# A change to a kernel

A Trainium2 kernel in Tile for eight cores. Each change is traced through the code before it is run; then its result is given, and at the end why.

## The inputs

From the reference program:

~~~python
kernel_name = 'mk_flamingo_gated_d2_seqx_r4_7fe27d'
~~~

The reference program's inputs, by name, type and shape, before any split over the cores:

~~~text
x: bfloat16 [32, 100, 256]
ctx_1024: bfloat16 [32, 361, 256]
g_xattn: bfloat16 [2]
g_ffn: bfloat16 [2]
L0_xattn_Q_weight: bfloat16 [256, 256]
L0_xattn_K_weight: bfloat16 [256, 256]
L0_xattn_V_weight: bfloat16 [256, 256]
L0_xattn_Q_A: bfloat16 [16, 256]
L0_xattn_Q_B: bfloat16 [256, 16]
L0_xattn_K_A: bfloat16 [16, 256]
L0_xattn_K_B: bfloat16 [256, 16]
L0_xattn_V_A: bfloat16 [16, 256]
L0_xattn_V_B: bfloat16 [256, 16]
L0_xattn_O_weight: bfloat16 [256, 256]
L0_ffn_gate_w: bfloat16 [8, 256]
L0_ffn_gate_b: bfloat16 [8]
L0_ffn_w1: bfloat16 [8, 1024, 256]
L0_ffn_b1: bfloat16 [8, 1024]
L0_ffn_w2: bfloat16 [8, 256, 1024]
L0_ffn_b2: bfloat16 [8, 256]
L1_ffn_w1: bfloat16 [1024, 256]
L1_ffn_b1: bfloat16 [1024]
L1_ffn_w2: bfloat16 [256, 1024]
L1_ffn_b2: bfloat16 [256]
L1_ffn_gamma: bfloat16 [256]
L1_ffn_beta: bfloat16 [256]
~~~

## The kernel

This version passes the check below. Parts that the changes do not touch are left out, as marked.

~~~python
from contextlib import ExitStack
from concourse import mybir
import concourse.bass as bass
ET = mybir.EngineType
ALU = mybir.AluOpType
AF = mybir.ActivationFunctionType
AX = mybir.AxisListType
BF = mybir.dt.bfloat16
F16 = mybir.dt.float16
F32 = mybir.dt.float32
I32 = mybir.dt.int32
U32 = mybir.dt.uint32
CORES = ("core_a", "core_b", "hbm")
GROUPS = [list(range(8))]
T = 100
NB = 4
NT = T * NB
D = 256
H = 1024
NE = 8
KS = [(0, 128), (128, 128), (256, 105)]
SK = 361
EPS = 1e-5
RND = 1536.0
def input_shard_spec():
    return {
        "x": (CORES, None, None),
        "ctx_1024": (CORES, None, None),
        "L0_ffn_w1": (CORES, None, None),
        "L0_ffn_w2": (CORES, None, None),
        "L1_ffn_w1": (CORES, None),
        "L1_ffn_w2": (None, CORES),
    }
def kernel(tc, ins, outs):
    nc = tc.nc
    V, S, G, PE = nc.vector, nc.scalar, nc.gpsimd, nc.tensor
    with tc.sbuf_pool(name="sb", bufs=1) as sb, tc.sbuf_pool(name="wk", bufs=4) as wk:
# ... lines 38 to 44 left out
        def tpsum(dt):
            n = 512 if dt == F32 else 1024
            return pT.tile([128, n], dt, name="tp", tag="tp")
        def mpsum():
            return pM.tile([128, 512], F32, name="mm", tag="mm")
        def apsum():
            return pA.tile([128, 512], F32, name="ac", tag="ac")
        order = ExitStack()
        order.enter_context(tc.manual_schedule(engines={ET.PE, ET.Pool, ET.DVE, ET.Activation}))
        onesb = sb.tile([128, 128], BF, name="onesb")
        V.memset(onesb[:], 1.0)
        idb = sb.tile([128, 128], BF, name="idb")
        G.affine_select(out=idb[:], in_=onesb[:], compare_op=ALU.is_equal, fill=0.0, base=0, pattern=[[1, 128]], channel_multiplier=-1)
        cen = sb.tile([128, 2, D + 1], BF, name="cen")
# ... lines 59 to 62 left out
        negh = sb.tile([128, 4], F32, name="negh")
        V.memset(negh[:], -0.5)
        onesf = sb.tile([128, 128], F32, name="onesf")
        V.memset(onesf[:], 1.0)
        cs = sb.tile([128, 33], F32, name="cs")
        V.memset(cs[:, 0:1], -200.0)
        xs = sb.tile([128, 2, 2 * NT], BF, name="xs")
        yTs = [sb.tile([128, 2, NT], BF, name=f"yT{i}") for i in range(3)]
        b1r = sb.tile([128, H], BF, name="b1r")
        hmT = [sb.tile([128, T], BF, name=f"hmT{i}") for i in range(3)]
        ld = nc.sync.dma_start
        xb = sb.tile([T, NB, D], BF, name="xb")
        w1n = ea.tile([128, 8, D], BF, name="w1n")
        w2n = ea.tile([128, 2, H], BF, name="w2n")
        w1s = ea.tile([128, D], BF, name="w1s")
        w2s = ea.tile([128, 2, 128], BF, name="w2s")
        cb = sb.tile([128, NB, 3, D], BF, name="cb")
        gts = sb.tile([128, 4], BF, name="gts")
        gw = sb.tile([8, D], BF, name="gw")
        gb = sb.tile([128, 8], BF, name="gb")
        b1n = sb.tile([8, H], BF, name="b1n")
        b2n = sb.tile([8, D], BF, name="b2n")
        gaB = sb.tile([128, D], BF, name="gaB")
        beB = sb.tile([128, D], BF, name="beB")
        b2B = sb.tile([128, D], BF, name="b2B")
        wqkvo, lA, lB, lBT = {}, {}, {}, {}
        for n in "QKV":
            lA[n] = ea.tile([128, D], BF, name="lA" + n)
            lBT[n] = ea.tile([128, D], BF, name="lBT" + n)
            V.memset(lA[n][:], 0.0)
            V.memset(lBT[n][:], 0.0)
        for n in "QKV":
            lB[n] = ea.tile([128, 2, 16], BF, name="lB" + n)
        def load_w(n):
            wqkvo[n] = ea.tile([128, 2, D], BF, name="w" + n)
            ld(out=wqkvo[n][:], in_=ins[f"L0_xattn_{n}_weight"].rearrange("(k p) e -> p k e", p=128))
        def load_lw(n):
            ld(out=lB[n][:], in_=ins[f"L0_xattn_{n}_B"].rearrange("(k p) r -> p k r", p=128))
            load_w(n)
            ld(out=lA[n][0:16, :], in_=ins[f"L0_xattn_{n}_A"][:, :])
# ... lines 103 to 127 left out
        G.dma_start(out=cb[0:105, :, 2], in_=ins["ctx_1024"][:, 256:361].rearrange("b p e -> p b e"))
        for b in range(2, NB):
            G.dma_start(out=cb[:, b, 0:2], in_=ins["ctx_1024"][b, 0:256].rearrange("(k p) e -> p k e", p=128))
        def warm(n, pool=None):
            ps = (pool or apsum)()
            for _ in range(n):
                PE.matmul(ps[:, 0:128], onesb[:], onesb[:], start=True, stop=True)
        warm(24)
        wsend = ea.tile([128, 4, 1024], BF, name="wsend")
        wall = [sb.tile([128, 8, 1024], BF, name=f"wall{i}") for i in range(4)]
        asend = sb.tile([128, 2], F32, name="asend")
        aall = sb.tile([128, 8, 2], F32, name="aall")
        lsend = ea.tile([128, 512], BF, name="lsend")
        lw = sb.tile([128, 8, 512], BF, name="lw")
        mine = sb.tile([T, NB, D], BF, name="mine")
        coll = ExitStack()
        cc = coll.enter_context(tc.collective(replica_groups=GROUPS, shared_outs=[w[:] for w in wall] + [aall[:], lw[:]], sems=6))
        def send(dst, src, i):
            return cc.remote_dma_broadcast_einops(dst, src, remote_sem=cc.sems[i], repeat="R p f -> S p R f")
        xT = ea.tile([128, 2, NT], BF, name="xT")
        st = sb.tile([T, NB, 6], F32, name="bnst")
        mv0 = sb.tile([T, NB, 2], F32, name="mv0")
        r0 = sb.tile([T, NB], F32, name="r0")
        incs = [None] * 4
        def x_t(k):
            ps = tpsum(BF)
            for b in range(NB):
                PE.transpose(ps[:, b * T:(b + 1) * T], xb[:, b, k * 128:(k + 1) * 128], idb[0:T, 0:T])
            S.copy(xT[:, k], ps[:, 0:NT])
        def w1_part(half, cp):
            ps = tpsum(BF)
            for k in range(2):
                for i in range(4):
                    PE.transpose(ps[:, (k * 4 + i) * 128:(k * 4 + i + 1) * 128], w1n[:, half * 4 + i, k * 128:(k + 1) * 128], idb[:])
            cp(wsend[:, half], ps[:])
        def w2_part(dt_, cp):
            ps = tpsum(BF)
            for ht in range(8):
                PE.transpose(ps[:, ht * 128:(ht + 1) * 128], w2n[:, dt_, ht * 128:(ht + 1) * 128], idb[:])
            cp(wsend[:, 2 + dt_], ps[:])
        def send_w(i):
            incs[i] = send(wall[i][:], wsend[:, i], i)
        wc, lm = {}, {}
        def lora_t(n):
            ps = tpsum(BF)
            for k in range(2):
                PE.transpose(ps[0:16, k * 128:(k + 1) * 128], lB[n][:, k], idb[:])
            S.copy(lBT[n][0:16, :], ps[0:16, 0:256])
        def lora_m(n, add=True):
            lm[n] = mpsum()
            for k in range(2):
                if add:
                    PE.matmul(lm[n][:, k * 256:(k + 1) * 256], idb[:], wqkvo[n][:, k], start=True, stop=False)
                PE.matmul(lm[n][:, k * 256:(k + 1) * 256], lBT[n][:, k * 128:(k + 1) * 128], lA[n][:, :], start=not add, stop=True)
            wc[n] = ea.tile([128, 2, D], BF, name="wc" + n)
        rsB = ea.tile([128, 2, 128], BF, name="rsB")
        def lora_q():
            m = lm["Q"]
            rs = wk.tile([128, 2], F32, name="rs")
            for k in range(2):
                V.scalar_tensor_tensor(out=wc["Q"][:, k], in0=m[:, k * 256:(k + 1) * 256], scalar=1.0, in1=wqkvo["Q"][:, k], op0=ALU.mult, op1=ALU.add, accum_out=rs[:, k:k + 1])
            for k in range(2):
                V.tensor_scalar(rsB[:, k], onesb[:], rs[:, k:k + 1], -1.0 / D, ALU.mult, ALU.mult)
        def lora_kv(n):
            S.copy(wc[n][:].rearrange("p k e -> p (k e)"), lm[n][:])
        def prod(dst, l, r, extra=None):
            m = mpsum()
            for e in range(2):
                for f in range(2):
                    PE.matmul(m[:, e * 256:(e + 1) * 256], l[:, f, e * 128:(e + 1) * 128], r[:, f], start=(f == 0), stop=(f == 1 and extra is None))
                for f in range(2 if extra is not None else 0):
                    PE.matmul(m[:, e * 256:(e + 1) * 256], extra[:, f], r[:, f], start=False, stop=(f == 1))
            S.copy(dst[:].rearrange("p k e -> p (k e)"), m[:])
        cT = [ea.tile([128, 2, SK], BF, name=f"cT{b}") for b in range(NB)]
        def ctx_t(b, cp):
            ps = tpsum(BF)
            for e in range(2):
                for kt, (k0, kn) in enumerate(KS):
                    PE.transpose(ps[:, e * 512 + k0:e * 512 + k0 + kn], cb[0:kn, b, kt, e * 128:(e + 1) * 128], idb[0:kn, 0:kn])
            cp(cT[b][:], ps[:].rearrange("p (e k) -> p e k", e=2)[:, :, 0:SK])
        Mw = ea.tile([128, 2, D], BF, name="Mw")
        qm = ea.tile([128, 2, NT], BF, name="qm")
        r16 = sb.tile([T, NB], F32, name="r16")
        r16n = sb.tile([T, NB], F32, name="r16n")
        tg = sb.tile([128, 4], F32, name="tg")
        ss = sb.tile([T, NB], F32, name="ss")
        at = [ea.tile([T, SK], BF, name=f"at{b}") for b in range(NB)]
        sm = {}
        def qm_k(k, cp):
            m = mpsum()
            for e in range(2):
                PE.matmul(m[:, 0:NT], Mw[:, e, k * 128:(k + 1) * 128], xT[:, e], start=(e == 0), stop=(e == 1))
            cp(qm[:, k], m[:, 0:NT])
        def score(b):
            m = mpsum()
            for e in range(2):
                PE.matmul(m[0:T, 0:SK], qm[:, e, b * T:(b + 1) * T], cT[b][:, e], start=(e == 0), stop=(e == 1))
            mx = wk.tile([T, 1], F32, name="mx")
            V.tensor_reduce(mx[:], m[0:T, 0:SK], AX.X, ALU.max)
            V.tensor_tensor(mx[:], mx[:], r16n[:, b:b + 1], ALU.mult)
            S.activation(at[b][:], m[0:T, 0:SK], AF.Exp, bias=mx[:], scale=r16[:, b:b + 1], accum_out=ss[:, b:b + 1])
        def norm(b):
            sc = wk.tile([T, 1], F32, name="sc")
            V.reciprocal(sc[:], ss[:, b:b + 1])
            V.tensor_scalar(at[b][:], at[b][:], sc[:], tg[0:T, 0:1], ALU.mult, ALU.mult)
        def split(src, shape, name):
            hl = ea.tile([shape[0], 2] + shape[1:], BF, name=name)
            V.tensor_copy(hl[:, 0], src)
            V.tensor_tensor(hl[:, 1], src, hl[:, 0], ALU.subtract)
            return hl
        def gproj(l, r, name):
            m = mpsum()
            for f in range(2):
                for i in range(2):
                    for d in range(2):
                        PE.matmul(m[:, f * 8:(f + 1) * 8], l[:, d, f * 128:(f + 1) * 128], r[:, i, d], start=(i == 0 and d == 0), stop=(i == 1 and d == 1))
            return split(m[:, 0:16].rearrange("p (f e) -> p f e", f=2), [128, 2, 8], name)
        lora_t("Q")
        warm(5)
        lora_m("Q", add=False)
        lora_t("K")
        warm(3)
        lora_m("K")
        lora_q()
        lora_kv("K")
        x_t(0)
        x_t(1)
        warm(4)
        for b in range(NB):
            V.bn_stats(st[:, b], xb[:, b])
        prod(Mw, wc["Q"], wc["K"], rsB)
        for b in range(NB):
            V.bn_aggr(mv0[:, b], st[:, b])
        G.tensor_scalar(r16[:], mv0[:, :, 1], float(D), D * EPS, ALU.mult, ALU.add)
        G.tensor_tensor(r16[:], r16[:], negh[0:T, :], ALU.pow)
        ctx_t(0, V.tensor_copy)
        ctx_t(1, V.tensor_copy)
        V.tensor_reduce(asend[:, 0:1], w1s[:], AX.X, ALU.add, apply_absolute_value=True)
        ctx_t(2, S.copy)
        S.activation(tg[:], gts[:], AF.Tanh)
        qm_k(0, S.copy)
        qm_k(1, V.tensor_copy)
        V.tensor_reduce(asend[:, 1:2], w2s[:].rearrange("p a b -> p (a b)"), AX.X, ALU.add, apply_absolute_value=True)
        ctx_t(3, S.copy)
        w1_part(0, V.tensor_copy)
        V.tensor_scalar(r16n[:], r16[:], -1.0, None, ALU.mult)
        lora_t("V")
        ps = tpsum(BF)
        for k in range(2):
            for f in range(2):
                PE.transpose(ps[:, (k * 2 + f) * 128:(k * 2 + f + 1) * 128], wqkvo["O"][:, f, k * 128:(k + 1) * 128], idb[:])
        woT = ea.tile([128, 2, D], BF, name="woT")
        S.copy(woT[:].rearrange("p k e -> p (k e)"), ps[:, 0:512])
        gwc = ea.tile([8, D], F32, name="gwc")
        gws = sb.tile([8, 1], F32, name="gws")
        gwh = ea.tile([8, 2, D], BF, name="gwh")
        gT = ea.tile([128, 2, 2, 8], BF, name="gT")
# ... lines 285 to 293 left out
        idh = sb.tile([128, 128], F16, name="idh")
        G.tensor_copy(idh[:], idb[:])
        triu = sb.tile([128, 128], BF, name="triu")
        G.affine_select(out=triu[:], in_=onesb[:], compare_op=ALU.is_gt, fill=0.0, base=0, pattern=[[1, 128]], channel_multiplier=-1)
        iot8 = sb.tile([128, 8], F32, name="iot8")
        G.iota(iot8[:], [[1, 8]], base=0, channel_multiplier=0, allow_small_or_imprecise_dtypes=True)
        iotp = sb.tile([128, NT], BF, name="iotp")
        G.iota(iotp[:], [[1, NT]], base=-200, channel_multiplier=0, allow_small_or_imprecise_dtypes=True)
        hold = sb.tile([1, 8], F32, name="hold")
        G.tensor_scalar(hold[:], gb[0:1, :], 1.0, None, ALU.mult)
# ... lines 304 to 309 left out
        x1 = sb.tile([T, NB, D], BF, name="x1")
        xc = sb.tile([T, NB, D + 1], BF, name="xc")
        s1 = sb.tile([T, NB], F32, name="s1")
        q1 = sb.tile([T, NB], F32, name="q1")
        nm1 = sb.tile([T, NB], F32, name="nm1")
        aT, ac = {}, {}
        def attn_a(b):
            ps = tpsum(BF)
            for kt, (k0, kn) in enumerate(KS):
                PE.transpose(ps[0:kn, kt * T:(kt + 1) * T], at[b][:, k0:k0 + kn], idb[0:T, 0:T])
            aT[b] = wk.tile([128, 3, T], BF, name="aT")
            V.tensor_copy(aT[b][:, 0:2].rearrange("p a b -> p (a b)"), ps[:, 0:2 * T])
            V.tensor_copy(aT[b][0:105, 2], ps[0:105, 2 * T:3 * T])
        def attn_b(b):
            m = mpsum()
            for e in range(2):
                for kt, (k0, kn) in enumerate(KS):
                    PE.matmul(m[:, e * T:(e + 1) * T], cb[0:kn, b, kt, e * 128:(e + 1) * 128], aT[b][0:kn, kt], start=(kt == 0), stop=(kt == 2))
            ac[b] = wk.tile([128, 2, T], BF, name="ac_")
            S.copy(ac[b][:].rearrange("p a b -> p (a b)"), m[:, 0:2 * T])
        def att_l(b):
            n = 0
            for l, r in ((xT[:, :, b * T:(b + 1) * T], gT), (ac[b][:], ng)):
                for e in range(2):
                    PE.matmul(lgp[0:T, b * 16:(b + 1) * 16].rearrange("p (i e) -> p i e", i=2), l[:, e], r[:, :, e], start=(n == 0), stop=(n == 3))
                    n += 1
        attn_a(0)
        norm(2)
        warm(4)
        attn_a(1)
        attn_b(0)
        norm(3)
        w1_part(1, V.tensor_copy)
        send_w(1)
        ps = tpsum(BF)
        for i in range(2):
            for k in range(2):
                PE.transpose(ps[:, (i * 2 + k) * 8:(i * 2 + k + 1) * 8], gwh[:, i, k * 128:(k + 1) * 128], idb[0:8, 0:8])
        V.tensor_copy(gT[:].rearrange("p i k e -> p (i k e)"), ps[:, 0:32])
        Nw = ea.tile([128, 2, D], BF, name="Nw")
# ... lines 350 to 354 left out
        def attn_c(b):
            m = mpsum()
            for e in range(2):
                PE.matmul(m[0:T, 0:D], ac[b][:, e], Nw[:, e], start=(e == 0), stop=(e == 1))
            V.scalar_tensor_tensor(out=x1[:, b], in0=m[0:T, 0:D], scalar=1.0, in1=xb[:, b], op0=ALU.mult, op1=ALU.add, accum_out=s1[:, b:b + 1])
            V.tensor_scalar(nm1[:, b:b + 1], s1[:, b:b + 1], -1.0 / D, None, ALU.mult)
        def attn_q(b):
            jk = wk.tile([T, D], BF, name="jk", bufs=2)
            S.activation(jk[:], x1[:, b], AF.Square, bias=nm1[:, b:b + 1], accum_out=q1[:, b:b + 1])
        mab = sb.tile([128, 2], F32, name="mab")
        sw = sb.tile([128, 2], F32, name="sw")
        qk = sb.tile([128, 2], F32, name="qk")
        asum = sb.tile([128, 2], F32, name="asum")
        qw = ea.tile([128, 2, D], BF, name="qw")
        l1 = {}
        def l1_a():
            cc.wait_inc(cc.sems[4], inc_a, acquire=[aall[:]])
            V.tensor_reduce(asum[:], aall[:].rearrange("p r c -> p c r"), AX.X, ALU.add)
            l1["m"] = apsum()
            PE.matmul(l1["m"][:, 0:2], onesf[:], asum[:], start=True, stop=True)
        def l1_b1():
            V.tensor_scalar(mab[:], l1["m"][:, 0:2], 1.0 / (H * D), EPS, ALU.mult, ALU.max)
            V.reciprocal(sw[:], mab[:])
            V.tensor_scalar(qk[:], mab[:], tg[:, 3:4], None, ALU.mult)
        def l1_b2():
            V.tensor_scalar(qw[:, 0], w1s[:], sw[:, 0:1], 192.0, ALU.mult, ALU.add)
            V.tensor_scalar(qw[:, 1], w2s[:].rearrange("p a b -> p (a b)"), sw[:, 1:2], 192.0, ALU.mult, ALU.add)
            V.tensor_scalar(qw[:], qw[:], 191.0, 193.0, ALU.max, ALU.min)
        def l1_c():
            ps = pY.tile([128, 1024], BF, name="my", tag="my")
            for i in range(4):
                PE.transpose(ps[:, i * 128:(i + 1) * 128], qw[:, i // 2, (i % 2) * 128:(i % 2 + 1) * 128], idb[:])
            V.tensor_scalar(lsend[:], ps[:, 0:512], 192.0, None, ALU.subtract)
        l1_a()
# ... lines 389 to 393 left out
        attn_q(0)
        warm(4)
        attn_c(1)
        w2_part(0, S.copy)
        send_w(2)
        attn_q(1)
        attn_b(3)
        attn_c(2)
        attn_q(2)
        warm(4)
        attn_c(3)
        attn_q(3)
        for b in range(NB):
            att_l(b)
        r1 = sb.tile([T, NB], F32, name="r1")
        lg = sb.tile([T, NB, 8], F32, name="lg")
        lg4 = lgp[0:T, 0:64].rearrange("p (b i e) -> p b i e", b=NB, i=2)
        m8 = sb.tile([T, NB, 8], F32, name="m8")
        i8 = sb.tile([T, NB, 8], U32, name="i8")
        tg1 = sb.tile([128, 1], F32, name="tg1")
        Gm = sb.tile([128, NB, 2, D], BF, name="Gm")
        def gate_a(lo, hi):
            G.tensor_scalar(r1[:, lo:hi], q1[:, lo:hi], D * EPS, None, ALU.add)
            G.tensor_tensor(r1[:, lo:hi], r1[:, lo:hi], negh[0:T, lo:hi], ALU.pow)
            V.tensor_copy(lg[:, lo:hi], lg4[:, lo:hi, 1])
            V.tensor_tensor(lg[:, lo:hi], lg[:, lo:hi], lg4[:, lo:hi, 0], ALU.add)
        def gate_b(lo, hi):
            V.tensor_tensor(lg[:, lo:hi], lg[:, lo:hi], r1[:, lo:hi].unsqueeze(2).to_broadcast([T, hi - lo, 8]), ALU.mult)
            V.tensor_tensor(lg[:, lo:hi], lg[:, lo:hi], gb[0:T].unsqueeze(1).to_broadcast([T, hi - lo, 8]), ALU.add)
            for b in range(lo, hi):
                V.max(out=m8[:, b], in_=lg[:, b])
            for b in range(lo, hi):
                V.max_index(out=i8[:, b], in_max=m8[:, b], in_values=lg[:, b])
        gm = {}
        def gmat(b):
            m = gm[b] = mpsum()
            for d in range(2):
                for kt, (k0, kn) in enumerate(KS):
                    PE.matmul(m[:, d * 256:(d + 1) * 256], cb[0:kn, b, kt, d * 128:(d + 1) * 128], cb[0:kn, b, kt], start=(kt == 0), stop=(kt == 2))
        def gmat_e(b):
            S.activation(Gm[:, b].rearrange("p a b -> p (a b)"), gm[b][:], AF.Copy, scale=tg1[:])
        V.tensor_scalar(tg1[:], tg[:, 1:2], 16.0 / T, None, ALU.mult)
        G.tensor_scalar(xc[:, :, D], nm1[:], -1.0, None, ALU.mult)
        gate_a(0, 3)
        gate_a(3, 4)
        gate_b(0, 3)
        def xc_(b):
            S.activation(xc[:, b, 0:D], x1[:, b], AF.Identity, bias=nm1[:, b:b + 1])
        gmat(0)
        gmat_e(0)
# ... lines 444 to 446 left out
        xc_(1)
        psw = tpsum(BF)
        for ht in range(8):
            PE.transpose(psw[:, ht * 128:(ht + 1) * 128], w2n[:, 1, ht * 128:(ht + 1) * 128], idb[:])
        gmat(2)
        b1T = sb.tile([128, 10, 8], F32, name="b1T")
        psb = tpsum(BF)
        for h in range(10):
            src = b1n[:, h * 128:(h + 1) * 128] if h < 8 else b2n[:, (h - 8) * 128:(h - 7) * 128]
            PE.transpose(psb[:, h * 8:(h + 1) * 8], src, idb[0:8, 0:8])
        gate_b(3, 4)
        ex = sb.tile([T, NB, 8], F32, name="ex")
        i2 = sb.tile([T, NB, 2], F32, name="i2")
        es = sb.tile([T, NB], F32, name="es")
        w_ = sb.tile([T, NB], F32, name="w_")
        p1 = sb.tile([T, NB], F32, name="p1")
        oh = sb.tile([T, NE, NB], BF, name="oh")
        t1 = sb.tile([T, NE, NB], F32, name="t1")
        reg = sb.tile([1, 16], I32, name="reg")
        nn = sb.tile([1, 8], F32, name="nn")
        pos = sb.tile([T, NB], F32, name="pos")
        V.tensor_tensor(ex[:], m8[:], m8[:, :, 0:1].to_broadcast([T, NB, 8]), ALU.subtract)
        V.tensor_copy(i2[:], i8[:, :, 0:2])
        V.scalar_tensor_tensor(out=es[:], in0=ex[:, :, 1], scalar=-87.3, in1=i2[:, :, 1], op0=ALU.is_gt, op1=ALU.mult)
        V.tensor_tensor(es[:], es[:], i2[:, :, 0], ALU.max)
        V.tensor_tensor(oh[:], es[:].unsqueeze(1).to_broadcast([T, NE, NB]), iot8[0:T].unsqueeze(2).to_broadcast([T, NE, NB]), ALU.is_equal)
        S.activation(ex[:], ex[:], AF.Exp)
        pc = apsum()
        PE.matmul(pc[:, 0:32], onesb[0:T, :], oh[:].rearrange("p e b -> p (e b)"), start=True, stop=True)
        PE.matmul(pc[0:T, 32:64], triu[0:T, 0:T], oh[:].rearrange("p e b -> p (e b)"), start=True, stop=True)
        S.copy(wsend[:, 3], psw[:])
        send_w(3)
        gmat(3)
        xc_(2)
        xc_(3)
        S.copy(b1T[:].rearrange("p k e -> p (k e)"), psb[:, 0:80])
        gmat_e(2)
        gd = sb.tile([1, 2], F32, name="gd")
# ... lines 485 to 498 left out
        V.scalar_tensor_tensor(out=p1[:], in0=p1[:], scalar=16.0, in1=r1[:], op0=ALU.mult, op1=ALU.mult)
        V.tensor_scalar(reg[:, 8:16], c4, 200.0, None, ALU.add)
        V.tensor_tensor(w_[:], w_[:], p1[:], ALU.mult)
        Pw = ea.tile([T, NB, NT], BF, name="Pw")
        Pm = sb.tile([T, NB, NT], BF, name="Pm")
        for b in range(NB):
            V.tensor_scalar(Pw[:, b], iotp[0:T], pos[:, b:b + 1], w_[:, b:b + 1], ALU.is_equal, ALU.mult)
        _, nreg = nc.values_load_multi_w_load_instructions(reg[0:1, 0:8], engines=(ET.PE, ET.Activation, ET.DVE), min_val=1, max_val=NT, skip_runtime_bounds_check_because="token counts of one core, clamped to at least 1")
        _, oreg = nc.values_load_multi_w_load_instructions(reg[0:1, 8:16], engines=(ET.DVE, ET.Pool), min_val=0, max_val=NT, skip_runtime_bounds_check_because="a prefix sum of token counts of one core")
        shr = {}
        def shapes(e):
            for nm, eng in (("pe", PE), ("act", S), ("dve", V)):
                h = eng.shape_register(e)
                eng.move_shape([h], [[(1, nreg[e])]])
                shr[nm, e] = h
        m = [mpsum(), mpsum()]
        for b in range(NB):
            for k in range(2):
                PE.matmul(m[k][:, 0:NT], xc[:, b, k * 128:(k + 1) * 128], Pw[:, b], start=(b == 0), stop=(b == 3))
        V.tensor_copy(xs[:, 0, 0:NT], m[0][:, 0:NT])
        S.copy(xs[:, 1, 0:NT], m[1][:, 0:NT])
        shapes(0)
        shapes(1)
# ... lines 522 to 532 left out
        b2t = sb.tile([T, D], F32, name="b2t")
        PT = sb.tile([T, NB, NT], BF, name="PT")
        yc = sb.tile([128, 2, 2 * NT], BF, name="yc")
        xe, hT, my = {}, {}, {}
        def dispatch(e):
            if not e:
                xe[e] = xs
                return
            xe[e] = wk.tile([128, 2, NT], BF, name="xe", tag="xe")
            V.tensor_copy(xe[e][:], xs[:, :, bass.ds(oreg[e], NT)])
        def up_down(e, downs):
            pieces = [(d, half, i) for d in downs for half in range(2) for i in range(4)]
            if e < NE:
                hT[e] = wk.tile([128, 8, NT], BF, name="hT", tag="hT", bufs=3)
            for ht in range(8):
                half, i = divmod(ht, 4)
                if e < NE:
                    m = pH.tile([128, 512], F32, name="mh", tag="mh")
                    for k in range(2):
                        PE.matmul(m[:, 0:NT].shape_from_register(shr["pe", e]), wall[half][:, e, (k * 4 + i) * 128:(k * 4 + i + 1) * 128],
                                  xe[e][:, k, 0:NT].shape_from_register(shr["pe", e]), start=(k == 0), stop=(k == 1))
                    if ht in (1, 4, 6):
                        V.tensor_scalar(hT[e][:, ht].shape_from_register(shr["dve", e]), m[:, 0:NT].shape_from_register(shr["dve", e]), b1T[:, ht, e:e + 1], 0.0, ALU.add, ALU.max)
                    else:
                        S.activation(hT[e][:, ht].shape_from_register(shr["act", e]), m[:, 0:NT].shape_from_register(shr["act", e]), AF.Relu, bias=b1T[:, ht, e:e + 1])
                for d, half, i in pieces[ht * len(pieces) // 8:(ht + 1) * len(pieces) // 8]:
                    yT = yTs[d % 3]
                    if not i:
                        my[d] = pY.tile([128, 512], F32, name="my", tag="my")
                    for h_ in (2 * i, 2 * i + 1):
                        PE.matmul(my[d][:, 0:NT].shape_from_register(shr["pe", d]), wall[2 + half][:, d, h_ * 128:(h_ + 1) * 128],
                                  hT[d][:, h_].shape_from_register(shr["pe", d]), start=(h_ == 0), stop=(h_ == 7))
                    if i < 3:
                        continue
                    if half:
                        V.tensor_scalar(yT[:, 1].shape_from_register(shr["dve", d]), my[d][:, 0:NT].shape_from_register(shr["dve", d]), b1T[:, 9, d:d + 1], None, ALU.add)
                    else:
                        S.activation(yT[:, 0].shape_from_register(shr["act", d]), my[d][:, 0:NT].shape_from_register(shr["act", d]), AF.Identity, bias=b1T[:, 8, d:d + 1])
                    if d == NE - 1:
                        V.tensor_copy(yc[:, half, bass.ds(oreg[d], NT)], yT[:, half])
                    elif half:
                        G.tensor_copy(yc[:, :, bass.ds(oreg[d], NT)], yT[:])
        def wpsum():
            return pW.tile([128, 512], F32, name="wm", tag="wm")
        def perm_t(p):
            ps = pY.tile([128, 1024], BF, name="my", tag="my")
            for b in range(NB):
                PE.transpose(ps[0:T, b * T:(b + 1) * T], Pm[:, b, p * T:(p + 1) * T], idb[0:T, 0:T])
            V.tensor_copy(PT[:, p], ps[0:T, 0:NT])
        dispatch(0)
        dispatch(1)
        for e in range(NE):
            up_down(e, [[], [], [0], [1, 2]][e] if e < 4 else [e - 1])
            if e < 2:
                (l1_c if e else l1_b2)()
                inc_l = send(lw[:], lsend[:], 5) if e else None
            elif e < 4:
                V.tensor_scalar(Pm[:, e], iotp[0:T], pos[:, e:e + 1], None, ALU.is_equal)
            if e + 2 < NE:
                dispatch(e + 2)
                shapes(e + 2)
            if e >= NE - NB:
                perm_t(e - NE + NB)
        up_down(NE, [NE - 1])
        warm(12, wpsum)
        G.tensor_scalar(gaB[:], gaB[:], 16.0, None, ALU.mult)
        G.tensor_scalar(b2t[:], b2B[0:T], tg[0:T, 3:4], None, ALU.mult)
        cc.wait_inc(cc.sems[5], inc_l, acquire=[lw[:]])
        coll.close()
        ps2.close()
        early.close()
        la = late.enter_context(tc.sbuf_pool(name="la", bufs=1, reuse_waits="tile"))
        every = [la.tile([T, 8, D], BF, name=f"every{b}") for b in range(NB)]
        cc = coll.enter_context(tc.collective(replica_groups=GROUPS, shared_outs=[e[:] for e in every], sems=4))
        pT = late.enter_context(tc.psum_pool(name="pT3", bufs=3))
        pM = late.enter_context(tc.psum_pool(name="pM3", bufs=2))
        pU = late.enter_context(tc.psum_pool(name="pU3", bufs=2))
        pW = late.enter_context(tc.psum_pool(name="pW3", bufs=1))
        ysb = la.tile([T, NB, D + 1], BF, name="ysb")
        psm = tpsum(F32)
        for hf in range(2):
            ps = tpsum(F32)
            for p in (2 * hf, 2 * hf + 1):
                for k in range(2):
                    PE.matmul(ps[0:T, (p % 2) * D:(p % 2 + 1) * D], yc[:, k, p * T:(p + 1) * T], cen[:, k, 0:D], start=(k == 0), stop=(k == 1))
            if hf:
                V.tensor_scalar(ysb[:, 2:4, 0:D], ps[0:T, 0:2 * D].rearrange("t (p d) -> t p d", p=2), tg[0:T, 2:3], None, ALU.mult)
            else:
                S.activation(ysb[:, 0:2, 0:D], ps[0:T, 0:2 * D].rearrange("t (p d) -> t p d", p=2), AF.Copy, scale=tg[0:T, 2:3])
        for p in range(NB):
            for k in range(2):
                PE.matmul(psm[0:T, p:p + 1], yc[:, k, p * T:(p + 1) * T], cen[:, k, D:D + 1], start=(k == 0), stop=(k == 1))
        V.tensor_scalar(ysb[:, :, D], psm[0:T, 0:NB], tg[0:T, 2:3], None, ALU.mult)
        warm(6, wpsum)
        x2 = la.tile([T, NB, D], BF, name="x2")
        x3 = la.tile([T, NB, D], F32, name="x3")
        x3b = la.tile([T, NB, D], F32, name="x3b")
        stt = {n: sb.tile([T, NB], F32, name=n) for n in ("m2", "q2_", "r2", "s3", "nm3", "q3", "r3")}
        def col(n, b):
            return stt[n][:, b:b + 1]
        def rstd(r, q, b):
            G.tensor_scalar(col(r, b), col(q, b), D * EPS, None, ALU.add)
            G.tensor_tensor(col(r, b), col(r, b), negh[0:T, 0:1], ALU.pow)
        def chain(b):
            t = {}
            def x2_mm():
                t["m"] = mpsum()
                PE.matmul(t["m"][0:T, 0:D + 1], idb[0:T, 0:T], xc[:, b], start=True, stop=False)
                for p in range(NB):
                    PE.matmul(t["m"][0:T, 0:D + 1], PT[:, p, b * T:(b + 1) * T], ysb[:, p], start=False, stop=(p == 3))
            def x2_ev():
                S.copy(x2[:, b], t["m"][0:T, 0:D])
            def x2_m():
                V.tensor_copy(col("m2", b), t["m"][0:T, D:D + 1])
            def x2_tr():
                t["p"] = tpsum(BF)
                for k in range(2):
                    PE.transpose(t["p"][:, k * T:(k + 1) * T], x2[:, b, k * 128:(k + 1) * 128], idb[0:T, 0:T])
            def x2_sq():
                jk = wk.tile([T, D], BF, name="jk", bufs=2)
                S.activation(jk[:], x2[:, b], AF.Square, accum_out=col("q2_", b))
            def x2_cp():
                t["x2T"] = la.tile([128, 2, T], BF, name="x2T", bufs=3)
                S.copy(t["x2T"][:].rearrange("p k t -> p (k t)"), t["p"][:, 0:2 * T])
            def x2_rs():
                rstd("r2", "q2_", b)
            def x3_mm():
                t["m"] = mpsum()
                for k in range(2):
                    PE.matmul(t["m"][0:T, 0:D], t["x2T"][:, k], Gm[:, b, k], start=(k == 0), stop=(k == 1))
            def x3_res():
                V.scalar_tensor_tensor(out=x3[:, b], in0=t["m"][0:T, 0:D], scalar=col("r2", b), in1=x2[:, b], op0=ALU.mult, op1=ALU.add, accum_out=col("s3", b))
            def nm3():
                V.tensor_scalar(col("nm3", b), col("s3", b), -1.0 / D, None, ALU.mult)
            def x3_sq():
                jk = wk.tile([T, D], BF, name="jk", bufs=2)
                S.activation(jk[:], x3[:, b], AF.Square, bias=col("nm3", b), accum_out=col("q3", b))
            def x3_c():
                t["h"] = la.tile([T, D], F32, name="h", bufs=3)
                S.activation(t["h"][:], x3[:, b], AF.Identity, bias=col("nm3", b))
            def x3_h():
                G.tensor_tensor(t["h"][:], t["h"][:], gaB[0:T], ALU.mult)
            def x3_rs():
                rstd("r3", "q3", b)
            def ln1():
                t["am"] = wk.tile([T, 4], F32, name="am")
                V.scalar_tensor_tensor(out=t["h"][:], in0=t["h"][:], scalar=col("r3", b), in1=beB[0:T], op0=ALU.mult, op1=ALU.add)
            def ln2():
                V.tensor_reduce(t["am"][:, 0:1], t["h"][:], AX.X, ALU.max, apply_absolute_value=True)
            def ln3():
                am = t["am"]
                V.tensor_scalar(am[:, 0:1], am[:, 0:1], EPS, 1.0 / 127, ALU.max, ALU.mult)
                V.reciprocal(am[:, 1:2], am[:, 0:1])
            def ln4():
                t["q"] = la.tile([T, D], F16, name="q", bufs=3)
                V.tensor_scalar(t["q"][:], t["h"][:], t["am"][:, 1:2], RND, ALU.mult, ALU.add)
            def hm():
                am = t["am"]
                t["hm"] = wk.tile([T, 2], BF, name="hm")
                G.tensor_tensor(am[:, 3:4], am[:, 1:2], sw[0:T, 0:1], ALU.mult)
                G.tensor_scalar(t["hm"][:, 0:1], am[:, 3:4], 1.0, None, ALU.mult)
                G.tensor_tensor(t["hm"][:, 1:2], am[:, 3:4], t["hm"][:, 0:1], ALU.subtract)
                G.tensor_tensor(am[:, 2:3], am[:, 0:1], mab[0:T, 0:1], ALU.mult)
            def q_tr():
                t["p"] = tpsum(F16)
                for k in range(2):
                    PE.transpose(t["p"][:, k * T:(k + 1) * T], t["q"][:, k * 128:(k + 1) * 128], idh[0:T, 0:T])
            def hm_tr():
                t["p2"] = tpsum(BF)
                PE.transpose(t["p2"][0:2, 0:T], t["hm"][:], idb[0:T, 0:T])
            def q_cp():
                t["qT"] = la.tile([128, 2, T], BF, name="qT", bufs=3)
                V.tensor_scalar(t["qT"][:].rearrange("p a b -> p (a b)"), t["p"][:, 0:2 * T], RND, None, ALU.subtract)
            def hm_cp():
                S.copy(hmT[b % 3][0:2, :], t["p2"][0:2, 0:T])
            def up0():
                t["m"] = [pU.tile([128, 512], F32, name="up", tag="up") for _ in range(2)]
                for hf, m in enumerate(t["m"]):
                    for k in range(2):
                        PE.matmul(m[0:T, :], t["qT"][:, k], lw[:, hf * 4:(hf + 1) * 4, k * 128:(k + 1) * 128], start=(k == 0), stop=False)
            def up1():
                for hf, m in enumerate(t["m"]):
                    PE.matmul(m[0:T, :], hmT[b % 3][:], b1r[:, hf * 512:(hf + 1) * 512], start=False, stop=True)
                t["g"] = la.tile([T, H], BF, name="g", bufs=3)
            def gelu(hf):
                def f():
                    S.activation(t["g"][:, hf * 512:(hf + 1) * 512], t["m"][hf][0:T, :], AF.Gelu, scale=t["am"][:, 2:3])
                return f
            parts = 2
            w = H // parts
            def g_max(i):
                def f():
                    if not i:
                        t["bm"] = wk.tile([T, 4], F32, name="bm")
                    V.tensor_reduce(t["bm"][:, i:i + 1], t["g"][:, i * w:(i + 1) * w], AX.X, ALU.max, apply_absolute_value=True)
                return f
            def x3_b():
                V.scalar_tensor_tensor(out=x3b[:, b], in0=x3[:, b], scalar=col("m2", b), in1=b2t[:], op0=ALU.add, op1=ALU.add)
            def g_sc():
                bm = t["bm"]
                V.tensor_tensor(bm[:, 0:1], bm[:, 0:1], bm[:, 1:2], ALU.max)
                V.tensor_scalar(bm[:, 0:1], bm[:, 0:1], EPS, 1.0 / 127, ALU.max, ALU.mult)
                V.reciprocal(bm[:, 2:3], bm[:, 0:1])
                t["q2"] = la.tile([T, H], F16, name="q2", bufs=3)
                t["g2T"] = la.tile([128, 8, T], BF, name="g2T", bufs=3)
            def bq():
                bm = t["bm"]
                G.tensor_tensor(bm[:, 3:4], bm[:, 0:1], qk[0:T, 1:2], ALU.mult)
            def g_q(i):
                def f():
                    V.tensor_scalar(t["q2"][:, i * w:(i + 1) * w], t["g"][:, i * w:(i + 1) * w], t["bm"][:, 2:3], RND, ALU.mult, ALU.add)
                return f
            def hs(i):
                return range(i * 8 // parts, (i + 1) * 8 // parts)
            def g_tr(i):
                def f():
                    t["p", i] = tpsum(F16)
                    for j, h_ in enumerate(hs(i)):
                        PE.transpose(t["p", i][:, j * T:(j + 1) * T], t["q2"][:, h_ * 128:(h_ + 1) * 128], idh[0:T, 0:T])
                return f
            def g_cp(i):
                def f():
                    S.activation(t["g2T"][:, hs(i)[0]:hs(i)[-1] + 1].rearrange("p a b -> p (a b)"), t["p", i][:, 0:len(hs(i)) * T], AF.Copy, bias=-RND)
                return f
            def down(i):
                def f():
                    if not i:
                        t["m"] = mpsum()
                    for h_ in hs(i):
                        PE.matmul(t["m"][0:T, 0:D], t["g2T"][:, h_], lw[:, h_, 256:512], start=(h_ == 0), stop=(h_ == 7))
                return f
            def out():
                V.scalar_tensor_tensor(out=mine[:, b], in0=t["m"][0:T, 0:D], scalar=t["bm"][:, 3:4], in1=x3b[:, b], op0=ALU.mult, op1=ALU.add)
            def give():
                inc = send(every[b][:], mine[:, b], b)
                cc.wait_inc(cc.sems[b], inc, acquire=[every[b][:]])
                ld(out=outs[0].rearrange("(r b) t d -> b t r d", b=NB)[b], in_=every[b][:])
            return {
                "x2_mm": x2_mm, "x2_m": x2_m, "x2_ev": x2_ev, "x2_sq": x2_sq, "x2_tr": x2_tr, "x2_rs": x2_rs, "x2_cp": x2_cp,
                "x3_mm": x3_mm, "x3_res": x3_res, "nm3": nm3, "x3_c": x3_c, "x3_b": x3_b, "x3_sq": x3_sq, "x3_h": x3_h, "x3_rs": x3_rs,
                "ln1": ln1, "ln2": ln2, "ln3": ln3, "ln4": ln4, "q_tr": q_tr, "q_cp": q_cp, "up0": up0, "hm": hm, "hm_tr": hm_tr,
                "hm_cp": hm_cp, "up1": up1, "gelu0": gelu(0), "max0": g_max(0), "gelu1": gelu(1), "max1": g_max(1), "g_sc": g_sc,
                "q0": g_q(0), "tr0": g_tr(0), "q1": g_q(1), "tr1": g_tr(1), "cp1": g_cp(1), "cp0": g_cp(0), "down0": down(0),
                "down1": down(1), "bq": bq, "out": out, "give": give,
            }
        steps = [chain(b) for b in range(NB)]
        for name in """
            x2_mm.0 x2_m.0 x2_mm.1 x2_ev.0 x2_sq.0 x2_tr.0 x2_ev.1 x2_mm.2 x2_rs.0 x2_cp.0 x2_tr.1 x2_sq.1 x2_ev.2 x2_m.1 x3_mm.0 x2_tr.2
            x2_m.2 x2_sq.2 x2_cp.1 x3_res.0 x2_rs.1 x3_mm.1 x2_rs.2 nm3.0 x2_cp.2 x3_res.1 x3_c.0 nm3.1 x3_b.0 x3_sq.0 x3_sq.1 x2_mm.3 x3_h.0
            x2_ev.3 x3_rs.0 x3_mm.2 x3_rs.1 x3_res.2 ln1.0 x3_c.1 ln2.0 x2_tr.3 nm3.2 x2_sq.3 x3_c.2 ln3.0 x3_h.1 x2_rs.3 x2_cp.3 ln4.0 q_tr.0
            x3_sq.2 ln1.1 x2_m.3 x3_h.2 x3_mm.3 q_cp.0 up0.0 ln2.1 x3_res.3 hm.0 ln3.1 x3_rs.2 x3_b.2 hm_tr.0 hm_cp.0 up1.0 ln4.1 q_tr.1 nm3.3
            ln1.2 ln2.2 hm.1 q_cp.1 ln3.2 gelu0.0 max0.0 gelu1.0 hm_tr.1 x3_sq.3 hm_cp.1 hm.2 ln4.2 x3_rs.3 up0.1 q_tr.2 max1.0 x3_c.3 up1.1
            x3_h.3 g_sc.0 q_cp.2 gelu0.1 gelu1.1 q0.0 hm_tr.2 ln1.3 tr0.0 q1.0 tr1.0 max0.1 ln2.3 cp1.0 hm_cp.2 max1.1 cp0.0 up0.2 up1.2
            gelu0.2 ln3.3 g_sc.1 ln4.3 hm.3 down0.0 q_tr.3 down1.0 q0.1 hm_tr.3 gelu1.2 max0.2 tr0.1 bq.1 hm_cp.3 q_cp.3 bq.0 up0.3 max1.2
            cp0.1 out.0 g_sc.2 q1.1 q0.2 q1.2 up1.3 tr0.2 gelu0.3 tr1.1 gelu1.3 max0.3 cp0.2 tr1.2 down0.1 down0.2 bq.2 cp1.2 give.0 cp1.1
            down1.2 max1.3 g_sc.3 q0.3 q1.3 down1.1 out.2 x3_b.1 tr0.3 cp0.3 tr1.3 down0.3 out.1 cp1.3 x3_b.3 down1.3 bq.3 give.2 out.3 give.1
            give.3
        """.split():
            n, b = name.split(".")
            if n == "w":
                warm(int(b), wpsum)
            else:
                steps[int(b)][n]()
        coll.close()
# ... lines 797 to 799 left out
~~~

## The check

Each version is built for the chip and then run in the instruction-level simulator with its race detector on. The run must end, and the outputs must be finite and agree with the reference within bounds. A version can fail by a data race, a semaphore race, a deadlock, NaN or inf, wrong values, a read of memory that it has not written, or a refusal by the build. The simulator fills memory that was never written with NaN and refuses most reads of bytes that still belong to an earlier tile. Tile gives a tile its slot at its first write; tiles of one tag take their slots in the order in which the code first writes them, while other ready work may be reordered; a deadlock over slots is found when the kernel is built. The race detector takes semaphore waits and drains, with what follows from them, as order. Queue order serves between TensorE's matmuls and transposes, except in the row-tile case below; on another engine it does not order a compute instruction's write after an earlier compute instruction's read, whatever the distance. It also counts as data races, when nothing orders them, two engines on one PSUM bank and 32-partition quadrant, reads included; two matmuls from different row tiles of one tiling mode into one bank and quadrant; and two Pool instructions in which different Q7 cores both read or both write the same 16 partitions, the cores being counted from each operand's start partition. A wait on an engine's compute instruction covers its earlier compute instructions. Most reads of SBUF or PSUM bytes last written under another tensor's name are refused, padding included.

## Change 1, to the kernel above

~~~diff
--- before.py
+++ after.py
@@ -568,9 +568,11 @@
                         V.tensor_scalar(yT[:, 1].shape_from_register(shr["dve", d]), my[d][:, 0:NT].shape_from_register(shr["dve", d]), b1T[:, 9, d:d + 1], None, ALU.add)
                     else:
                         S.activation(yT[:, 0].shape_from_register(shr["act", d]), my[d][:, 0:NT].shape_from_register(shr["act", d]), AF.Identity, bias=b1T[:, 8, d:d + 1])
-                    if d == NE - 1:
+                    if d == NE - 2 and half:
+                        V.tensor_copy(yc[:, :, bass.ds(oreg[d], NT)], yT[:])
+                    elif d == NE - 1:
                         V.tensor_copy(yc[:, half, bass.ds(oreg[d], NT)], yT[:, half])
-                    elif half:
+                    elif half and d < NE - 2:
                         G.tensor_copy(yc[:, :, bass.ds(oreg[d], NT)], yT[:])
         def wpsum():
             return pW.tile([128, 512], F32, name="wm", tag="wm")
@@ -595,7 +597,7 @@
                 perm_t(e - NE + NB)
         up_down(NE, [NE - 1])
         warm(12, wpsum)
-        G.tensor_scalar(gaB[:], gaB[:], 16.0, None, ALU.mult)
+        G.tensor_scalar(gaB[:], gaB[:], -16.0 / D, None, ALU.mult)
         G.tensor_scalar(b2t[:], b2B[0:T], tg[0:T, 3:4], None, ALU.mult)
         cc.wait_inc(cc.sems[5], inc_l, acquire=[lw[:]])
         coll.close()
@@ -609,29 +611,23 @@
         pU = late.enter_context(tc.psum_pool(name="pU3", bufs=2))
         pW = late.enter_context(tc.psum_pool(name="pW3", bufs=1))
         ysb = la.tile([T, NB, D + 1], BF, name="ysb")
-        psm = tpsum(F32)
-        for hf in range(2):
-            ps = tpsum(F32)
-            for p in (2 * hf, 2 * hf + 1):
-                for k in range(2):
-                    PE.matmul(ps[0:T, (p % 2) * D:(p % 2 + 1) * D], yc[:, k, p * T:(p + 1) * T], cen[:, k, 0:D], start=(k == 0), stop=(k == 1))
-            if hf:
-                V.tensor_scalar(ysb[:, 2:4, 0:D], ps[0:T, 0:2 * D].rearrange("t (p d) -> t p d", p=2), tg[0:T, 2:3], None, ALU.mult)
+        for p in range(NB):
+            ps = mpsum() if p == 3 else tpsum(F32)
+            for k in range(2):
+                PE.matmul(ps[0:T, 0:D + 1], yc[:, k, p * T:(p + 1) * T], cen[:, k], start=(k == 0), stop=(k == 1))
+            if p % 2:
+                V.tensor_scalar(ysb[:, p], ps[0:T, 0:D + 1], tg[0:T, 2:3], None, ALU.mult)
             else:
-                S.activation(ysb[:, 0:2, 0:D], ps[0:T, 0:2 * D].rearrange("t (p d) -> t p d", p=2), AF.Copy, scale=tg[0:T, 2:3])
-        for p in range(NB):
-            for k in range(2):
-                PE.matmul(psm[0:T, p:p + 1], yc[:, k, p * T:(p + 1) * T], cen[:, k, D:D + 1], start=(k == 0), stop=(k == 1))
-        V.tensor_scalar(ysb[:, :, D], psm[0:T, 0:NB], tg[0:T, 2:3], None, ALU.mult)
-        warm(6, wpsum)
+                S.activation(ysb[:, p], ps[0:T, 0:D + 1], AF.Copy, scale=tg[0:T, 2:3])
+        warm(4, wpsum)
         x2 = la.tile([T, NB, D], BF, name="x2")
         x3 = la.tile([T, NB, D], F32, name="x3")
         x3b = la.tile([T, NB, D], F32, name="x3b")
-        stt = {n: sb.tile([T, NB], F32, name=n) for n in ("m2", "q2_", "r2", "s3", "nm3", "q3", "r3")}
+        stt = {n: sb.tile([T, NB], F32, name=n) for n in ("m2", "q2_", "r2", "s3", "q3", "r3")}
         def col(n, b):
             return stt[n][:, b:b + 1]
-        def rstd(r, q, b):
-            G.tensor_scalar(col(r, b), col(q, b), D * EPS, None, ALU.add)
+        def rstd(r, q, b, scale=1.0):
+            G.tensor_scalar(col(r, b), col(q, b), scale, D * EPS, ALU.mult, ALU.add)
             G.tensor_tensor(col(r, b), col(r, b), negh[0:T, 0:1], ALU.pow)
         def chain(b):
             t = {}
@@ -662,18 +658,16 @@
                     PE.matmul(t["m"][0:T, 0:D], t["x2T"][:, k], Gm[:, b, k], start=(k == 0), stop=(k == 1))
             def x3_res():
                 V.scalar_tensor_tensor(out=x3[:, b], in0=t["m"][0:T, 0:D], scalar=col("r2", b), in1=x2[:, b], op0=ALU.mult, op1=ALU.add, accum_out=col("s3", b))
-            def nm3():
-                V.tensor_scalar(col("nm3", b), col("s3", b), -1.0 / D, None, ALU.mult)
             def x3_sq():
                 jk = wk.tile([T, D], BF, name="jk", bufs=2)
-                S.activation(jk[:], x3[:, b], AF.Square, bias=col("nm3", b), accum_out=col("q3", b))
+                S.activation(jk[:], x3[:, b], AF.Square, bias=col("s3", b), scale=-float(D), accum_out=col("q3", b))
             def x3_c():
                 t["h"] = la.tile([T, D], F32, name="h", bufs=3)
-                S.activation(t["h"][:], x3[:, b], AF.Identity, bias=col("nm3", b))
+                S.activation(t["h"][:], x3[:, b], AF.Identity, bias=col("s3", b), scale=-float(D))
             def x3_h():
                 G.tensor_tensor(t["h"][:], t["h"][:], gaB[0:T], ALU.mult)
             def x3_rs():
-                rstd("r3", "q3", b)
+                rstd("r3", "q3", b, D ** -2.0)
             def ln1():
                 t["am"] = wk.tile([T, 4], F32, name="am")
                 V.scalar_tensor_tensor(out=t["h"][:], in0=t["h"][:], scalar=col("r3", b), in1=beB[0:T], op0=ALU.mult, op1=ALU.add)
@@ -726,6 +720,10 @@
                         t["bm"] = wk.tile([T, 4], F32, name="bm")
                     V.tensor_reduce(t["bm"][:, i:i + 1], t["g"][:, i * w:(i + 1) * w], AX.X, ALU.max, apply_absolute_value=True)
                 return f
+            def x3_m():
+                S.activation(x3b[:, b], x3[:, b], AF.Identity, bias=col("m2", b))
+            def x3_a():
+                G.tensor_tensor(x3b[:, b], x3b[:, b], b2t[:], ALU.add)
             def x3_b():
                 V.scalar_tensor_tensor(out=x3b[:, b], in0=x3[:, b], scalar=col("m2", b), in1=b2t[:], op0=ALU.add, op1=ALU.add)
             def g_sc():
@@ -768,24 +766,24 @@
                 cc.wait_inc(cc.sems[b], inc, acquire=[every[b][:]])
                 ld(out=outs[0].rearrange("(r b) t d -> b t r d", b=NB)[b], in_=every[b][:])
             return {
-                "x2_mm": x2_mm, "x2_m": x2_m, "x2_ev": x2_ev, "x2_sq": x2_sq, "x2_tr": x2_tr, "x2_rs": x2_rs, "x2_cp": x2_cp,
-                "x3_mm": x3_mm, "x3_res": x3_res, "nm3": nm3, "x3_c": x3_c, "x3_b": x3_b, "x3_sq": x3_sq, "x3_h": x3_h, "x3_rs": x3_rs,
-                "ln1": ln1, "ln2": ln2, "ln3": ln3, "ln4": ln4, "q_tr": q_tr, "q_cp": q_cp, "up0": up0, "hm": hm, "hm_tr": hm_tr,
-                "hm_cp": hm_cp, "up1": up1, "gelu0": gelu(0), "max0": g_max(0), "gelu1": gelu(1), "max1": g_max(1), "g_sc": g_sc,
-                "q0": g_q(0), "tr0": g_tr(0), "q1": g_q(1), "tr1": g_tr(1), "cp1": g_cp(1), "cp0": g_cp(0), "down0": down(0),
-                "down1": down(1), "bq": bq, "out": out, "give": give,
+                "x2_mm": x2_mm, "x2_m": x2_m, "x2_ev": x2_ev, "x2_tr": x2_tr, "x2_sq": x2_sq, "x2_cp": x2_cp, "x3_mm": x3_mm,
+                "x2_rs": x2_rs, "x3_res": x3_res, "x3_sq": x3_sq, "x3_rs": x3_rs, "x3_c": x3_c, "x3_h": x3_h, "ln1": ln1, "ln2": ln2,
+                "ln3": ln3, "hm": hm, "ln4": ln4, "q_tr": q_tr, "hm_tr": hm_tr, "x3_m": x3_m, "q_cp": q_cp, "hm_cp": hm_cp, "up0": up0,
+                "up1": up1, "gelu0": gelu(0), "gelu1": gelu(1), "x3_b": x3_b, "x3_a": x3_a, "max0": g_max(0), "max1": g_max(1),
+                "g_sc": g_sc, "q0": g_q(0), "tr0": g_tr(0), "cp0": g_cp(0), "bq": bq, "q1": g_q(1), "tr1": g_tr(1), "down0": down(0),
+                "cp1": g_cp(1), "down1": down(1), "out": out, "give": give,
             }
         steps = [chain(b) for b in range(NB)]
         for name in """
-            x2_mm.0 x2_m.0 x2_mm.1 x2_ev.0 x2_sq.0 x2_tr.0 x2_ev.1 x2_mm.2 x2_rs.0 x2_cp.0 x2_tr.1 x2_sq.1 x2_ev.2 x2_m.1 x3_mm.0 x2_tr.2
-            x2_m.2 x2_sq.2 x2_cp.1 x3_res.0 x2_rs.1 x3_mm.1 x2_rs.2 nm3.0 x2_cp.2 x3_res.1 x3_c.0 nm3.1 x3_b.0 x3_sq.0 x3_sq.1 x2_mm.3 x3_h.0
-            x2_ev.3 x3_rs.0 x3_mm.2 x3_rs.1 x3_res.2 ln1.0 x3_c.1 ln2.0 x2_tr.3 nm3.2 x2_sq.3 x3_c.2 ln3.0 x3_h.1 x2_rs.3 x2_cp.3 ln4.0 q_tr.0
-            x3_sq.2 ln1.1 x2_m.3 x3_h.2 x3_mm.3 q_cp.0 up0.0 ln2.1 x3_res.3 hm.0 ln3.1 x3_rs.2 x3_b.2 hm_tr.0 hm_cp.0 up1.0 ln4.1 q_tr.1 nm3.3
-            ln1.2 ln2.2 hm.1 q_cp.1 ln3.2 gelu0.0 max0.0 gelu1.0 hm_tr.1 x3_sq.3 hm_cp.1 hm.2 ln4.2 x3_rs.3 up0.1 q_tr.2 max1.0 x3_c.3 up1.1
-            x3_h.3 g_sc.0 q_cp.2 gelu0.1 gelu1.1 q0.0 hm_tr.2 ln1.3 tr0.0 q1.0 tr1.0 max0.1 ln2.3 cp1.0 hm_cp.2 max1.1 cp0.0 up0.2 up1.2
-            gelu0.2 ln3.3 g_sc.1 ln4.3 hm.3 down0.0 q_tr.3 down1.0 q0.1 hm_tr.3 gelu1.2 max0.2 tr0.1 bq.1 hm_cp.3 q_cp.3 bq.0 up0.3 max1.2
-            cp0.1 out.0 g_sc.2 q1.1 q0.2 q1.2 up1.3 tr0.2 gelu0.3 tr1.1 gelu1.3 max0.3 cp0.2 tr1.2 down0.1 down0.2 bq.2 cp1.2 give.0 cp1.1
-            down1.2 max1.3 g_sc.3 q0.3 q1.3 down1.1 out.2 x3_b.1 tr0.3 cp0.3 tr1.3 down0.3 out.1 cp1.3 x3_b.3 down1.3 bq.3 give.2 out.3 give.1
+            x2_mm.0 x2_m.0 x2_ev.0 x2_mm.2 x2_tr.0 x2_sq.0 x2_m.2 x2_mm.1 x2_ev.2 x2_cp.0 x2_sq.2 x2_tr.2 x2_ev.1 x3_mm.0 x2_m.1 x2_rs.0
+            x2_tr.1 x2_sq.1 x2_rs.2 x2_cp.1 x3_res.0 x3_sq.0 x2_rs.1 x3_mm.1 x2_cp.2 x3_rs.0 x3_c.0 x3_res.1 x3_mm.2 x3_res.2 x3_sq.1 x2_mm.3
+            x3_c.2 x3_c.1 x3_h.0 x3_rs.1 ln1.0 ln2.0 x3_h.1 ln3.0 hm.0 x2_ev.3 x3_h.2 ln4.0 x3_sq.2 x2_sq.3 x2_rs.3 x2_tr.3 q_tr.0 x2_cp.3
+            x3_mm.3 ln1.1 hm_tr.0 x3_m.1 q_cp.0 ln2.1 hm_cp.0 ln3.1 up0.0 up1.0 gelu0.0 x3_rs.2 ln4.1 x3_res.3 hm.1 gelu1.0 x3_b.0 ln1.2
+            q_tr.1 hm_tr.1 hm_cp.1 x3_a.1 x3_c.3 x3_sq.3 q_cp.1 x3_h.3 up0.1 max0.0 ln2.2 max1.0 ln3.2 up1.1 x3_rs.3 g_sc.0 ln4.2 q_tr.2 hm.2
+            q0.0 ln1.3 q_cp.2 gelu0.1 gelu1.1 tr0.0 hm_tr.2 cp0.0 ln2.3 hm_cp.2 up0.2 bq.0 up1.2 x3_m.2 max0.1 q1.0 tr1.0 gelu0.2 down0.0
+            ln3.3 max1.1 hm.3 ln4.3 q_tr.3 x2_m.3 g_sc.1 q_cp.3 max0.2 cp1.0 down1.0 gelu1.2 out.0 hm_tr.3 hm_cp.3 x3_a.2 max1.2 give.0 up0.3
+            up1.3 gelu0.3 q0.1 g_sc.2 q1.1 tr0.1 tr1.1 q0.2 max0.3 q1.2 cp0.1 gelu1.3 max1.3 g_sc.3 tr0.2 bq.1 down0.1 tr1.2 q0.3 q1.3 cp1.1
+            cp0.2 down1.1 down0.2 tr0.3 bq.3 tr1.3 out.1 cp1.2 cp0.3 bq.2 down1.2 out.2 give.2 cp1.3 down0.3 down1.3 x3_b.3 out.3 give.1
             give.3
         """.split():
             n, b = name.split(".")
~~~

### Trace

1. The diff, hunk by hunk.
 - `up_down`: the `yc` copy for d = 6 goes from Pool to DVE; Pool keeps d < 6, and d = 7 stays as two DVE halves.
 - `gaB` is scaled by -16/D instead of 16.
 - The `ysb` block now has one PSUM tile per p (three of tag `tp`, one of tag `mm`), each 257 fp32 columns wide; `psm` is gone and `warm` drops from 6 to 4.
 - `nm3` is removed; `rstd` gains a scale.
 - `x3_sq` and `x3_c` take bias `s3` and scale -D.
 - `x3_m` (ACT) and `x3_a` (Pool) are added as another way to write `x3b`.
 - The step list is reordered. This touches tags `tp`, `mm`, `up`, `h`, `g`, `q2`, `g2T`, and the dictionary entries `t["m"]` and `t["p"]`.

2. The `yc` copy. For d = 5, half = 1, the third arm runs on Pool. For d = 6, half = 0, no arm runs; half = 1 runs `V.tensor_copy(yc[:, :, bass.ds(oreg[d], NT)], yT[:])`. For d = 7 each half copies on DVE. Is `oreg` loaded on DVE? Its engines are `(ET.DVE, ET.Pool)`, so it is. The NT-wide windows overlap, so d = 6 must land after d = 5 and before d = 7. These are tile accesses in traced order, and Tile adds the cross-engine wait after Pool's d = 5. All operands are SBUF, bf16 to bf16, and `yT[:]` is read whole as it was before. This place holds.

3. The arithmetic of the norm. `h = -D*x3 + s3 = -D*(x3 - mean)`, and multiplying by gamma*(-16/D) gives 16*gamma*(x3 - mean), the old value. `q3` becomes D^2 times the old sum, and `rstd("r3", "q3", b, D ** -2.0)` undoes that: q*scale + D*EPS. The factor 16/256 is a power of two, so bf16 `gaB` loses nothing. The Trainium skill gives ACTIVATE as func(scale*in + bias), which is the form used here. No remaining line reads `nm3`.

4. The `ysb` block. p = 0, 1, 2 take the three `tp` slots and p = 3 takes `mm` slot A. Each tile holds 257 fp32 = 1028 bytes, within a 2 KiB bank. `cen[:, k]` is [128, 257]. Both matmuls of a p form one group in their own bank, so no group's `first_mm` clears another's bits. Evacuation covers `ps[0:T, 0:D + 1]`, exactly what was written, into `ysb[:, p]`, 257 wide. Column D of `ysb` therefore still gets a writer for every p.

5. Is there a cycle over the slots under the new order?
 - `tp` (3 slots), in order: x2_tr.0, x2_tr.2, x2_tr.1, x2_tr.3, q_tr.0, hm_tr.0, q_tr.1, hm_tr.1, q_tr.2, tr0.0, hm_tr.2, tr1.0, q_tr.3, hm_tr.3, tr0.1, tr1.1, tr0.2, tr1.2, tr0.3, tr1.3. For each from the fourth on, the evacuation three earlier comes first in the list: x2_cp.0 precedes x2_tr.3, q_cp.2 precedes tr1.0, cp0.0 precedes q_tr.3, cp1.1 precedes tr0.3, cp0.2 precedes tr1.3.
 - `up` (2 slots): gelu1.0 precedes up0.1, gelu1.1 precedes up0.2, gelu1.2 precedes up0.3.
 - Ring `h` (3): x3_c.3 follows ln4.0. `hmT[0]`: hm_cp.3 follows up1.0.
 No cycle in these.

6. The `mm` tag (2 slots), run by hand: p = 3 in A, x2_mm.0 in B, x2_mm.2 in A, x2_mm.1 in B, x3_mm.0 in A, x3_mm.1 in B, x3_mm.2 in A, x2_mm.3 in B, x3_mm.3 in A, down0.0 in B. Readers between: x2_m.0 and x2_ev.0 precede x2_mm.1; x2_m.2 and x2_ev.2 precede x3_mm.0; x2_ev.1 and x2_m.1 precede x3_mm.1; x3_res.0 precedes x3_mm.2; x3_res.1 precedes x2_mm.3; x3_res.2 precedes x3_mm.3. For chain 3, x2_ev.3 comes before x3_mm.3. Where does x2_m.3 stand?

7. Both functions assign the same key: `x2_mm` does `t["m"] = mpsum()` and `x3_mm` does `t["m"] = mpsum()`. `x2_m` reads `t["m"][0:T, D:D + 1]` at the moment it is traced. For chains 0, 1, 2 it is named before x3_mm of that chain. For chain 3 the new list has `x2_mm.3`, then `x2_ev.3`, then `x2_cp.3 x3_mm.3`, and only much later `q_tr.3 x2_m.3 g_sc.1`. The old list had `x2_m.3 x3_h.2 x3_mm.3`, the safe order. Does anything restore `t["m"]` of chain 3 in between? The next assignment is up0.3, which comes after x2_m.3, so the entry is the x3_mm.3 tile.

8. What lies in column 256 of that tile? `x3_mm` writes `t["m"][0:T, 0:D]`, columns 0 to 255 only, so byte 1024 onward of the tile has no writer under its name. In slot A that column was last written by x2_mm.2, or by p = 3 earlier: an earlier tile's bytes. So x2_m.3 reads [100, 1] of data that the x3_mm.3 tile never wrote. The mean column of chain 3 in the x2_mm.3 tile is never read. No wait can alter this, since it is the Python binding that chose the tile.

9. The remaining places, briefly. `x3_m.1` then `x3_a.1`, and `x3_m.2` then `x3_a.2`, write and then add to `x3b` before out.1 and out.2. `x3_b.0` precedes out.0 and `x3_b.3` precedes out.3. `x3_a` has only SBUF operands on Pool. `m2` columns 1 and 2 are written before their use; column 3 feeds `x3_b.3` with whatever step 8 delivers.

10. Weighing. The slots and arithmetic hold. The certain fault, on every schedule, is the late x2_m.3 addressing column 256 of a tile whose writer stops at column 255. It comes before any output of chain 3, so the forecast is a refused read of bytes that belong to an earlier tile.

Verdict before the run: it reads memory that it has not written, or goes out of bounds (chance of passing: 3 in 100).

### Result

The version read memory that it had not written, or went out of bounds.

~~~text
concourse.bass_interp.WorkerFailure: Worker process crashed during simulation: 1 (exit code 1), 3 (exit code 1), 7 (exit code 1), 8 (exit code 1)
Worker 1 raised RuntimeError: Attempt to read data for psum tensor mm_1611 (id: 161) accessed memory that's potentially conflicting with
- mm_1506 (line 49, id: 150)
(The other workers' errors are in this exception's `raised`, and on stderr.)
~~~

## Trying a fix

Steps 7 and 8 found this fault. The refused mm_1611 fits the `x3_mm.3` tile, whose column 256 nobody wrote; mm_1506 is an earlier `mm` tile from line 49, the `return` in `mpsum`. A repair is to trace `x2_m.3` before `x3_mm.3` rebinds `t["m"]`.

~~~diff
--- before.py
+++ after.py
@@ -778,9 +778,9 @@
             x2_mm.0 x2_m.0 x2_ev.0 x2_mm.2 x2_tr.0 x2_sq.0 x2_m.2 x2_mm.1 x2_ev.2 x2_cp.0 x2_sq.2 x2_tr.2 x2_ev.1 x3_mm.0 x2_m.1 x2_rs.0
             x2_tr.1 x2_sq.1 x2_rs.2 x2_cp.1 x3_res.0 x3_sq.0 x2_rs.1 x3_mm.1 x2_cp.2 x3_rs.0 x3_c.0 x3_res.1 x3_mm.2 x3_res.2 x3_sq.1 x2_mm.3
-            x3_c.2 x3_c.1 x3_h.0 x3_rs.1 ln1.0 ln2.0 x3_h.1 ln3.0 hm.0 x2_ev.3 x3_h.2 ln4.0 x3_sq.2 x2_sq.3 x2_rs.3 x2_tr.3 q_tr.0 x2_cp.3
+            x3_c.2 x3_c.1 x3_h.0 x3_rs.1 ln1.0 ln2.0 x3_h.1 ln3.0 hm.0 x2_ev.3 x3_h.2 ln4.0 x2_m.3 x3_sq.2 x2_sq.3 x2_rs.3 x2_tr.3 q_tr.0 x2_cp.3
             x3_mm.3 ln1.1 hm_tr.0 x3_m.1 q_cp.0 ln2.1 hm_cp.0 ln3.1 up0.0 up1.0 gelu0.0 x3_rs.2 ln4.1 x3_res.3 hm.1 gelu1.0 x3_b.0 ln1.2
             q_tr.1 hm_tr.1 hm_cp.1 x3_a.1 x3_c.3 x3_sq.3 q_cp.1 x3_h.3 up0.1 max0.0 ln2.2 max1.0 ln3.2 up1.1 x3_rs.3 g_sc.0 ln4.2 q_tr.2 hm.2
             q0.0 ln1.3 q_cp.2 gelu0.1 gelu1.1 tr0.0 hm_tr.2 cp0.0 ln2.3 hm_cp.2 up0.2 bq.0 up1.2 x3_m.2 max0.1 q1.0 tr1.0 gelu0.2 down0.0
-            ln3.3 max1.1 hm.3 ln4.3 q_tr.3 x2_m.3 g_sc.1 q_cp.3 max0.2 cp1.0 down1.0 gelu1.2 out.0 hm_tr.3 hm_cp.3 x3_a.2 max1.2 give.0 up0.3
+            ln3.3 max1.1 hm.3 ln4.3 q_tr.3 g_sc.1 q_cp.3 max0.2 cp1.0 down1.0 gelu1.2 out.0 hm_tr.3 hm_cp.3 x3_a.2 max1.2 give.0 up0.3
             up1.3 gelu0.3 q0.1 g_sc.2 q1.1 tr0.1 tr1.1 q0.2 max0.3 q1.2 cp0.1 gelu1.3 max1.3 g_sc.3 tr0.2 bq.1 down0.1 tr1.2 q0.3 q1.3 cp1.1
             cp0.2 down1.1 down0.2 tr0.3 bq.3 tr1.3 out.1 cp1.2 cp0.3 bq.2 down1.2 out.2 give.2 cp1.3 down0.3 down1.3 x3_b.3 out.3 give.1
~~~

`x2_m.3` now reads column 256 of the `x2_mm.3` tile, which that matmul group writes 257 columns wide. The tile's slot B is next taken by `down0.0`, well after the moved read, so the move adds no slot cycle; Tile orders it against `x2_ev.3` on the same bank. Every other reader of `t["m"]` and `t["p"]` precedes its next rebinding. What remains is a hidden second fault, such as a rounding difference from the rescaled norm, which looks unlikely. Chance of passing: 91 in 100.

The patched version passed the check.

The pass confirms that tracing `x2_m.3` before `x3_mm.3` rebinds `t["m"]` ends the refused read; the patched version was not run on a chip. The patch cures the fault and gives up only the late place of `x2_m.3` in the DVE order. A key of its own for the x2 tile, in `x2_mm`, `x2_ev` and `x2_m`, is another place to mend. The norm's rescaling stayed within the check's bounds.

## Why change 1 failed

The deciding rule is the code's own: a step reads the tile that its dictionary key names when the step is traced, and waits order accesses without changing that choice. The refusal of bytes owned by an earlier tile is the checker's. The kernel before the change shared the key too, but its list had `x2_m.3` before `x3_mm.3`.

A chip would be harmed (not run): the Trainium skill's PSUM page says that bytes a matmul does not write keep their old data, so `m2` of chain 3 would take another tile's column, by slot alternation the mean column of chain 2, and carry it through `x3_b.3` into the output.

The trace in hindsight. The forecast was right, and steps 7 and 8 decided it. Step 8 left two candidates for the earlier tile, `x2_mm.2` "or by p = 3 earlier"; strict alternation puts `x2_mm.2` after p = 3 in slot A, so it was the last to write column 256 there. The failing run did not test the values of steps 2 to 4. The patched version keeps the `yc` copies, the rescaled norm and the `ysb` block, and its pass bears them out within the check's bounds. It also bears out step 5: a deadlock over slots is found at the build, and the version was built and ran to its end.

To carry over. When a list of traced steps is reordered, check for each step that reads a shared dictionary key which step last assigned that key, and whether that tile's writer covers the columns read.
